# A change to a kernel

A Trainium2 kernel in raw Bass. Each change is traced through the code before it is run; then its result is given, and at the end why.

## The inputs

The reference program's inputs, by name, type and shape:

~~~text
x: float32 [2, 1024, 256]
ctx_512: float32 [2, 77, 128]
g_xattn: float32 [2]
g_ffn: float32 [2]
L0_xattn_Wq: float32 [256, 256]
L0_xattn_bq: float32 [256]
L0_xattn_Wk: float32 [128, 256]
L0_xattn_bk: float32 [256]
L0_xattn_Wv: float32 [128, 256]
L0_xattn_bv: float32 [256]
L0_ffn_w1: float32 [256, 1024]
L0_ffn_b1: float32 [1024]
L0_ffn_w2: float32 [1024, 256]
L0_ffn_b2: float32 [256]
L1_xattn_Wq: float32 [256, 256]
L1_xattn_bq: float32 [256]
L1_xattn_Wk: float32 [128, 256]
L1_xattn_bk: float32 [256]
L1_xattn_Wv: float32 [128, 256]
L1_xattn_bv: float32 [256]
L1_xattn_Wo: float32 [256, 256]
L1_xattn_bo: float32 [256]
L1_ffn_wg: float32 [256, 8]
L1_ffn_w1: float32 [8, 256, 1024]
L1_ffn_b1: float32 [8, 1024]
L1_ffn_w2: float32 [8, 1024, 256]
L1_ffn_b2: float32 [8, 256]
~~~

## The kernel

This version passes the check below. Parts that the changes do not touch are left out, as marked.

~~~python
from contextlib import ExitStack
import concourse.bass as bass
from concourse import mybir
F32 = mybir.dt.float32
F32R = mybir.dt.float32r
BF16 = mybir.dt.bfloat16
I32 = mybir.dt.int32
U32 = mybir.dt.uint32
ALU = mybir.AluOpType
ACT = mybir.ActivationFunctionType
AX_X = mybir.AxisListType.X
P = 128
# ... lines 13 to 19 left out
ROUNDS = ([(0, c) for c in range(4)] + [(1, c) for c in range(4)]
          + [(2, 0), (2, 1), (2, 2), (3, 0), (2, 3), (3, 1), (3, 2), (3, 3), (3, 4)])
PIECES = [(0, 4), (4, 4), (8, 4), (12, 2), (14, 2)]
# ... lines 23 to 26 left out
def flamingo_gated_two_layers(nc, x, ctx_512, g_xattn, g_ffn,
                              Wq0, bq0, Wk0, bk0, Wv0, bv0, w1_0, b1_0, w2_0, b2_0,
                              Wq1, bq1, Wk1, bk1, Wv1, bv1, Wo1, bo1, wg, w1, b1, w2, b2, out):
    B, S, D = x.shape
# ... lines 31 to 35 left out
    NC = NT // 4
    KD = D // P
    PAIRS = FF // (2 * P)
# ... lines 39 to 45 left out
    NB_PAIRS = NC * PAIRS
    RING = 2 * PAIRS
    BLOCKS = [(0, 0, 2), (0, 2, 2)] + [(e, 0, 4) for e in range(1, NE - 1)] + [(NE - 1, 0, 2), (NE - 1, 2, 2)]
# ... lines 49 to 57 left out
    with ExitStack() as ctx:
        def sb(name, shape, dt=F32):
            return ctx.enter_context(nc.sbuf_tensor(name, shape, dt))
        def sem(name):
            return ctx.enter_context(nc.semaphore(name))
        xr = sb("residual", [P, NT, D])
        w_hi = sb("w_hi", [P, RING, 2, 2, 256], F32R)
        w_lo = sb("w_lo", [P, RING, 2, 2, 256], F32R)
        w_raw = sb("w_raw", [P, 2, 2, 2, 256])
        xn = sb("xn", [P, 2, 4, D])
        xT_hi = sb("xT_hi", [P, 2, KD, 512], F32R)
        xT_lo = sb("xT_lo", [P, 2, KD, 512], F32R)
# ... lines 70 to 103 left out
        PS = ctx.enter_context(nc.psum_tensor("PS", [P, 8, 512], F32))
# ... lines 105 to 200 left out
        gate_bf = spare[:, 1568:1616].bitcast(BF16).rearrange("p (a k t) -> p a k t", a=3, k=2)
        b2e_bc = kv[:, 0:NE * D].rearrange("p (e d) -> p e d", e=NE)
        tg_unit = small[:, 19:20]
        b2_hl, ones_b2 = w_lo[0:33, 7, 0, 0, :], w_lo[0:33, 7, 0, 1, 0:P]
        b2_raw = b2_bc[0:33, :]
        ones_hl, bq_pad = w_hi[0:33, 7, 0, 0, 0:P], w_hi[0:33, 7, 0, 1, 0:2 * KP]
        bq_pad = bq_pad.rearrange("p (b k) -> p b k", b=2)
        bq_hl = bq_pad[:, :, 0:KEYS]
        pick_row = w_hi[:, 5, :, :, :].rearrange("p a b c -> p (a b c)").rearrange("p (r n) -> p r n", n=P)
        minus_ident = w_hi[:, 6, 1, 0, 0:P]
        bias_hl, bias_hi = w_hi[:, 6, 0, 0, 0:P], w_hi[:, 6, 0, 1, 0:P]
        gD = view(0, 2, 2, 512)
        yD = view(2048, 2, 4, D)
        tD = view(4096, 4, D)
        T = PS[:, 0:2, :]
        H = PS[:, 2:6, :].rearrange("p (s f) n -> p s f n", s=2)
        O = PS[:, 6:8, :].rearrange("p b (t d) -> p (b t) d", d=D)
        SA_pad = [PS[:, 2 + 2 * i, 0:4 * KP].rearrange("p (t n) -> p t n", t=4) for i in range(2)]
        SA = [s[:, :, 0:KEYS] for s in SA_pad]
        ATA = [PS[:, 3 + 2 * i, :] for i in range(2)]
        SC = PS[:, 2:5, :]
        AT0, AT1, PV = PS[:, 5, :], PS[:, 6, :], PS[:, 7, 0:2 * (P + HH)]
        O_last = PS[:, 1:2, 0:D]
        def turned_bank(r):
            if r in (NR - 2, NR - 1):
                return PS[:, 4 + r - NR, :].rearrange("p (k n) -> p k n", k=KD)
            return T
        def logit_columns_bank(c):
            return T[0:NE, 0, :] if c < 3 else PS[0:NE, 4, 256 * (c - 3):256 * (c - 2)]
        def logit_rows_bank(c):
            return LG if c < 3 else PS[:, 7, 288 + 16 * (c - 3):304 + 16 * (c - 3)].rearrange("p (t e) -> p t e", t=2)
        slot_sums = PS[:, 7, 0:96]
        LG = PS[:, 1, 0:4 * NE].rearrange("p (t e) -> p t e", t=4)
        def score_set(i):
            return [pair for pair in (i, 3 + i, 6 + i) if pair < HEADS // 2]
        x_loaded = [sem(f"x_loaded{c}") for c in range(NC)]
        ctx_loaded = sem("ctx_loaded")
        wq0_loaded = sem("wq0_loaded")
        b0_loaded = sem("b0_loaded")
        v0_loaded = sem("v0_loaded")
        v1_loaded = sem("v1_loaded")
        query_loaded = sem("query_loaded")
        setup_loaded = sem("setup_loaded")
        late_loaded = sem("late_loaded")
        raw_loaded = [sem(f"raw_loaded{s}") for s in range(2)]
        consts_made = sem("consts_made")
        pool_chain = sem("pool_chain")
        dve_chain = sem("dve_chain")
        act_chain = sem("act_chain")
        setup_psum = sem("setup_psum")
        ctx_copied = sem("ctx_copied")
        wqT_copied = sem("wqT_copied")
        kt_copied = sem("kt_copied")
        kw_copied = sem("kw_copied")
        v0_copied = sem("v0_copied")
        v1_psum = sem("v1_psum")
        v1_copied = sem("v1_copied")
        v1_placed = sem("v1_placed")
        bq_ready = sem("bq_ready")
        ones_ready = sem("ones_ready")
        bias_copied = sem("bias_copied")
        par_ready = sem("par_ready")
        pick_ready = sem("pick_ready")
        vblk_zeroed = sem("vblk_zeroed")
        bo_psum = sem("bo_psum")
        bo_ready = sem("bo_ready")
        keys_placed = sem("keys_placed")
        late_split = sem("late_split")
        tanh_ready = sem("tanh_ready")
        w_hi_ready = sem("w_hi_ready")
        w_lo_ready = sem("w_lo_ready")
        var_ready = sem("var_ready")
        rstd_ready = sem("rstd_ready")
        xn_ready = sem("xn_ready")
        xn_saved = [sem(f"xn_saved{s}") for s in range(2)]
        tr_ready = sem("tr_ready")
# ... lines 277 to 282 stand in the diff
        a_exp = sem("a_exp")
        a_tr = sem("a_tr")
        a_trcopied = sem("a_trcopied")
        a_pv = sem("a_pv")
        x1_ready = sem("x1_ready")
        hid_ready = sem("hid_ready")
        shift_ready = sem("shift_ready")
        bias_split = sem("bias_split")
        knot_ready = sem("knot_ready")
        gelu_ready = sem("gelu_ready")
        rise_ready = sem("rise_ready")
        weighted = sem("weighted")
        grid_ready = sem("grid_ready")
        quant_ready = sem("quant_ready")
        hhi_ready = sem("hhi_ready")
        hlo_ready = sem("hlo_ready")
        hT_used = sem("hT_used")
        half_done = sem("half_done")
        o_free = sem("o_free")
        x2_ready = sem("x2_ready")
        q_ready = sem("q_ready")
        q_copied = sem("q_copied")
        c_scores = sem("c_scores")
        c_shift = sem("c_shift")
        c_exp = sem("c_exp")
        c_trA = sem("c_trA")
        c_trB = sem("c_trB")
        c_copA = sem("c_copA")
# ... lines 311 to 319 left out
        lgT_ready = sem("lgT_ready")
# ... lines 321 to 330 left out
        idx_ready = sem("idx_ready")
# ... lines 332 to 341 left out
        NR = len(ROUNDS)
        def tiles_of(r):
            if r >= NR:
                return INPUTS[min(r - NR, NE)][1:]
# ... lines 346 to 358 left out
        def round_used(eng, r):
            s, c = ROUNDS[r] if r < NR else (4, 0)
            if s == 0:
                eng.wait_ge(a_scores, c + 1)
            elif s == 1:
                eng.wait_ge(hid_ready, PAIRS * (c + 1))
            elif s == 2:
                eng.wait_ge(q_ready, c + 1)
            elif s == 3:
                eng.wait_ge(lgT_ready, c + 1)
            else:
                eng.wait_ge(hid_ready, NB_PAIRS + PAIRS * (r - NR + 1))
        def step_of(G):
            n, p = divmod(G, PAIRS)
            e, first, count = BLOCKS[n]
            r = NR + (n if e == 0 else e + 1)
            return e, p, first, count, r
# ... lines 376 to 384 left out
        def _(sp):
# ... lines 386 to 391 left out
            def rows(src):
# ... lines 393 to 403 left out
            later(bias_rows[B1_0 - 4:B1_0 + 4, :], rows(b1_0))
            later(bias_rows[B1 - 4:B1 - 4 + 8 * NE, :], b1.rearrange("e (r p) -> (e r) p", p=P))
            for at_row, src in ((BQ1, bq1), (BK1, bk1), (BV1, bv1)):
                later(bias_rows[at_row - 4:at_row - 2, :], rows(src))
            for row in (0, 32):
                later(b1_rows[row:row + 8, :], rows(b1_0))
# ... lines 410 to 438 left out
            def place_values(j, h):
                a, b = max(KEYS * h, P * j), min(KEYS * (h + 1), P * (j + 1))
                heads = slice(HD * h, HD * h + HD)
# ... lines 442 to 466 left out
        def _(pool):
# ... lines 468 to 500 left out
            def low_parts(u, a=0, b=2):
                if a == 0:
                    pool.wait_ge(w_hi_ready, u + 1)
                ins = pool.tensor_tensor(w_lo[:, u % RING, a:b, :, :].rearrange("p a b c -> p (a b c)"),
                                         w_raw[:, u % 2, a:b, :, :].rearrange("p a b c -> p (a b c)"),
                                         w_hi[:, u % RING, a:b, :, :].rearrange("p a b c -> p (a b c)").bitcast(F32),
                                         ALU.subtract)
# ... lines 508 to 514 left out
            pool.memset(Vblk[:, :, :, 0:P], 0.0).then_inc(vblk_zeroed, 1)
            power(2)
            for c in range(1, NC):
                pool.wait_ge(a_scores, c + 1)
                low_parts(c - 1, 0, 1)
                power(c + 2)
                low_parts(c - 1, 1, 2)
            low_parts(NC - 1, 0, 1)
            low_parts(NC - 1, 1, 2)
            power(NC + 2)
            power(NC + 3)
            power(2 * NC)
            pool.wait_ge(hT_used, NB_PAIRS)
            flag = dict(allow_small_or_imprecise_dtypes=True)
            pool.iota(iota_e, pattern=[[1, NE]], base=0, channel_multiplier=0, **flag).then_inc(rt_consts, 1)
            pool.iota(tile_of, pattern=[[0, 2], [1, NT]], base=0, channel_multiplier=0, **flag).then_inc(rt_consts, 1)
            pool.iota(places, pattern=[[1, P], [0, 2]], base=0, channel_multiplier=0, **flag).then_inc(rt_consts, 1)
            pool.iota(part1, pattern=[[1, 1]], base=1, channel_multiplier=1, **flag).then_inc(rt_consts, 1)
            link(pool.memset(notfirst, 1.0))
            pool.memset(notfirst[:, :, 0:1], 0.0).then_inc(rt_consts, 1)
            for c in range(NC):
                if c + 1 < NC:
                    power(round_of(2, c + 1))
                low_parts(PAIRS + 2 * c)
                if c >= 1:
                    power(round_of(3, c - 1))
                if c == NC - 1:
                    power(round_of(3, 3))
# ... lines 543 to 553 stand in the diff
                    pool.indirect_dma_start(xn[:, (NR + i) % 2, j, :], None, normed_rows,
                                            bass.IndirectOffsetOnAxis(ap=src_idx[:, a:a + 1].bitcast(U32), axis=0),
                                            bounds_check=TOK - 1, oob_is_err=False).then_inc(gathered[i % 2][j], 16)
            def scatter(e):
                if e == 0:
                    pool.wait_ge(out_init, 16 * len(PIECES))
                else:
                    pool.wait_ge(added, 64 * e)
                for j in range(4):
                    a = 4 * e + j
                    pool.wait_ge(y_ready, a + 1)
                    pool.indirect_dma_start(out_rows,
                                            bass.IndirectOffsetOnAxis(ap=dst_idx[:, a:a + 1].bitcast(U32), axis=0),
                                            yD[:, e % 2, j, :], None, bounds_check=TOK - 1, oob_is_err=False,
                                            compute_op=ALU.add).then_inc(added, 16)
            for i in range(3):
                gather(i)
            for e in range(NE):
                if e + 3 < len(INPUTS):
                    gather(e + 3)
                scatter(e)
            pool.wait_ge(added, 64 * NE)
        @block.scalar
        def _(act):
            def link(ins, n=[0]):
                n[0] += 1
                ins.then_inc(act_chain, 1)
                act.wait_ge(act_chain, n[0])
            def x_hi(r):
                act.wait_ge(tr_ready, r + 1)
                if r >= 2:
# ... lines 585 to 590 stand in the diff
            def x_copy(r):
                act.wait_ge(tr_ready, r + 1)
                if r >= 2:
                    round_used(act, r - 2)
                act.activation((xT_even, xT_odd)[r % 2], T, ACT.Copy).then_inc(xlo_ready, 1)
            def high_parts(u):
                act.wait_ge(raw_loaded[u % 2], 32 * (u // 2 + 1))
                if u == RING - 1:
                    act.wait_ge(a_scores, NC)
                if u >= RING:
                    v = u - RING
                    act.wait_ge(hT_used, NB_PAIRS if v < PAIRS else NB_PAIRS + v + 1)
                act.activation(w_hi[:, u % RING, :, :, :].rearrange("p a b c -> p (a b c)"),
                               w_raw[:, u % 2, :, :, :].rearrange("p a b c -> p (a b c)"),
                               ACT.Copy).then_inc(w_hi_ready, 1)
            act.dma_start(ctx_sb[0:KEYS, :, :], ctx_512.rearrange("b k d -> k b d")).then_inc(ctx_loaded, 16)
            act.dma_start(wk0_sb, Wk0).then_inc(ctx_loaded, 16)
            for at_row, src in ((BK0, bk0), (BQ0, bq0)):
                act.dma_start(bias_rows0[at_row:at_row + 2, :], src.rearrange("(r p) -> r p", p=P)).then_inc(b0_loaded, 16)
            act.wait_ge(setup_psum, 1)
            act.activation(ctxT, PS[:, 2, 0:2 * KEYS].rearrange("p (b k) -> p b k", b=2), ACT.Copy).then_inc(ctx_copied, 1)
            act.wait_ge(setup_psum, 2)
            act.activation(biasT[:, 0:4], PS[:, 4, 320:324], ACT.Copy).then_inc(ctx_copied, 1)
            act.wait_ge(ctx_copied, 2)
            for m in range(KD):
                ins = act.activation(KT0[:, m, :], PS[:, 4, m * 2 * KEYS:(m + 1) * 2 * KEYS], ACT.Identity,
                                     bias=biasT[:, BK0 + m:BK0 + m + 1])
            ins.then_inc(kt_copied, 1)
            act.wait_ge(setup_psum, 3)
            act.activation(wqT, PS[:, 3, :].rearrange("p (k d) -> p k d", k=KD), ACT.Copy).then_inc(wqT_copied, 1)
# ... lines 621 to 623 left out
            act.activation(bq_hl, PS[0:33, 5, 0:2 * KEYS].rearrange("p (b k) -> p b k", b=2), ACT.Copy).then_inc(kw_copied, 1)
            act.activation(KW, PS[:, 6, 0:KD * 2 * KEYS].rearrange("p (m b k) -> p m b k", m=KD, b=2),
                           ACT.Copy).then_inc(kw_copied, 1)
# ... lines 627 to 629 left out
            act.activation(V1[0:KEYS, :, :], PS[0:KEYS, 7, :].rearrange("p (b d) -> p b d", b=2),
                           ACT.Copy).then_inc(v1_copied, 1)
# ... lines 632 to 638 left out
            def first_values():
                act.wait_ge(setup_psum, 5)
                act.wait_ge(tanh_ready, 1)
                act.activation(V0[0:KEYS, :, :], PS[0:KEYS, 6, :].rearrange("p (b d) -> p b d", b=2), ACT.Copy,
                               scale=tg[0:KEYS, 0:1]).then_inc(v0_copied, 1)
            def second_keys():
                act.wait_ge(setup_psum, 6)
                act.activation(biasT[:, 4:NBR], PS[:, 5, 320:320 + NBR - 4], ACT.Copy).then_inc(bias_copied, 1)
                act.wait_ge(bias_copied, 1)
                act.wait_ge(par_ready, 1)
                for h in range(2):
                    ins = act.activation(parbk[:, h, :], biasT[:, BK1:BK1 + KD], ACT.Copy, scale=par[:, h:h + 1])
# ... lines 651 to 656 left out
            for c in range(NC):
# ... lines 658 to 660 left out
                else:
                    x_hi(NC)
# ... lines 663 to 665 left out
                act.activation(eAT[0:KEYS, :], ATA[c % 2][0:KEYS, :], ACT.Copy).then_inc(a_trcopied, 1)
# ... lines 667 to 669 left out
            def apply(r):
                act.wait_ge(shift_ready, 1 if r < 2 * NC else 2)
                act.wait_ge(tr_ready, r - 1)
# ... lines 673 to 679 left out
            def to_grid(g):
# ... lines 681 to 683 left out
                act.activation(aB[:, g % 2, :, :], H[:, g % 2, :, :], ACT.Identity,
                               bias=small[:, 18:19]).then_inc(grid_ready, 1)
            def ffn_output(c):
                act.wait_ge(hT_used, PAIRS * (c + 1))
                act.wait_ge(tr_ready, NC + c + 2)
                act.activation(xn[:, (c + 1) % 2, :, :].bitcast(I32), O, ACT.Copy, scale=256.0).then_inc(o_free, 1)
# ... lines 690 to 694 left out
            act.activation(minus_ident, ident[:, :], ACT.Copy, scale=-1.0).then_inc(minus_ready, 1)
            act.activation(small[:, 20:21], small[:, 16:17], ACT.Gelu)
            to_grid(0)
            for g in range(NB_PAIRS + 1):
                r = NC + g // PAIRS + 1
                if g < NB_PAIRS:
# ... lines 701 to 709 left out
                    if g == PAIRS - 1:
                        act.wait_ge(bo_psum, 1)
                        act.activation(bo_bc[:, :], T[:, 0, 0:D], ACT.Copy).then_inc(bo_ready, 1)
                if g == NB_PAIRS:
                    copy_queries(0)
                if g >= 1:
# ... lines 716 to 719 left out
                    act.activation(hT_hi[:, k % 4, :, :], hB[:, k % 2, :, :].bitcast(I32), ACT.Copy,
# ... lines 721 to 723 left out
                if g < NB_PAIRS:
                    if g % PAIRS == 0:
                        x_hi(r)
# ... lines 727 to 730 left out
            def copy_logits(c):
# ... lines 732 to 735 left out
                act.activation(lgT[0:NE, 0:n], logit_columns_bank(c)[:, 0:n], ACT.Copy).then_inc(lgT_copied, 1)
            for t in range(NT + 2):
                if 1 <= t <= NT:
# ... lines 739 to 742 left out
                    act.activation(eT[:, 0:4, :], AT0.rearrange("p (j n) -> p j n", j=4),
                                   ACT.Copy).then_inc(c_copA, 1)
                    act.wait_ge(c_trB, s + 1)
                    act.activation(eT[:, 4:8, :], AT1.rearrange("p (j n) -> p j n", j=4),
                                   ACT.Copy).then_inc(c_copB, 1)
                    act.wait_ge(c_trA, 2 * s + 2)
                    n = HK - (KJ - 1) * P
                    act.activation(eT[0:n, 8:10, :], AT0[0:n, 0:2 * P].rearrange("p (j n) -> p j n", j=2),
                                   ACT.Copy).then_inc(c_copA, 1)
                c = t // 4
                if t % 4 == 2 and c + 1 < NC:
                    x_hi(round_of(2, c + 1))
                if t % 4 == 3 and c + 1 < NC:
                    copy_queries(c + 1)
                if t in (8, 12, 16):
                    x_hi(round_of(3, TURN_AT[t]))
                if t in COLUMNS_AT:
                    copy_logits(COLUMNS_AT[t])
                if t >= 2:
                    s = t - 2
                    act.wait_ge(c_ctr, s + 1)
                    act.activation(concT[:, s % 2, :, :], AT1[:, 0:256].rearrange("p (k n) -> p k n", k=2),
                                   ACT.Copy).then_inc(c_ctcopied, 1)
                if t == NT:
                    x_hi(round_of(3, 3))
                if t < NT:
                    for i, heads in enumerate((slice(0, 12), slice(12, 16))):
                        act.wait_ge(c_shift, 2 * t + 1 + i)
                        act.activation(eC[:, t % 2, heads, :], eC[:, t % 2, heads, :], ACT.Exp, scale=HD ** -0.5
                                       ).then_inc(c_exp, 1)
                    if t == 0:
                        ffn_output(NC - 1)
                    if t == 1:
                        act.wait_ge(hT_used, NB_PAIRS)
                    if t % 2 == 1:
                        high_parts(PAIRS + t // 2)
            copy_logits(2)
            copy_logits(3)
            x_hi(round_of(3, 4))
            copy_logits(4)
            act.wait_ge(rt_in, 1)
            act.activation(elog, elog, ACT.Exp).then_inc(rt_exp, 1)
# ... lines 785 to 791 stand in the diff
                if G >= 2:
                    act.wait_ge(hlo_ready, NB_PAIRS + G - 1)
                for f in range(2):
                    col = B1 + 8 * e + 2 * p + f
                    act.activation(gD[:, G % 2, f, 0:P * n], H[:, G % 2, f, 0:P * n], ACT.Gelu,
                                   bias=biasT[:, col:col + 1]).then_inc(e_gelu, 1)
                if G in INPUT_AT:
                    x_hi(NR + INPUT_AT.index(G))
                u = 2 * PAIRS + G - LAG - 1
                if 3 * PAIRS <= u < (NE + 1) * PAIRS:
                    high_parts(u)
        @block.vector
        def _(dve):
            marks = [0]
            def mark(ins):
                marks[0] += 1
                ins.then_inc(dve_chain, 1)
                return marks[0]
            def link(ins):
                dve.wait_ge(dve_chain, mark(ins))
            def stats(r):
                stage, c = ROUNDS[r]
                x_ready(dve, stage, c)
                if r >= NS:
                    dve.wait_ge(rstd_ready, r - NS + 1)
                first, n = tiles_of(r)
                for i in range(n):
                    ins = dve.bn_stats(st[:, r % 2, i, :], xr[:, first + i, :])
# ... lines 820 to 825 left out
            def apply(r):
                dve.wait_ge(rstd_ready, r + 1)
                if r >= 2:
                    dve.wait_ge(tr_ready, r - 1)
                if saves_before(r):
                    dve.wait_ge(xn_saved[r % 2], 16 * saves_before(r))
                first, n = tiles_of(r)
                for i in range(n):
                    ins = dve.tensor_scalar(xn[:, r % 2, i, :], xr[:, first + i, :],
                                            mv[:, r % NS, i, 0:1], rstd[:, r % NS, i:i + 1],
                                            ALU.subtract, ALU.mult)
                ins.then_inc(xn_ready, 1)
            def x_lo(r):
                dve.wait_ge(xhi_ready, r - NC + 1)
                n = P * tiles_of(r)[1]
                dve.tensor_tensor(xT_lo[:, r % 2, :, 0:n], turned_bank(r)[:, :, 0:n], xT_hi[:, r % 2, :, 0:n].bitcast(F32),
                                  ALU.subtract).then_inc(xlo_ready, 1)
# ... lines 843 to 857 left out
            dve.tensor_tensor(bq_hl[32:33], PS[32:33, 5, 0:2 * KEYS].rearrange("p (b k) -> p b k", b=2),
                              bq_hl[32:33].bitcast(F32),
                              ALU.subtract).then_inc(bq_ready, 1)
            apply(1)
            stats(2)
            def split_first_bias():
# ... lines 864 to 866 left out
                dve.tensor_tensor(bias_hl[32:40, :], b1_rows[32:40, :], bias_hi[32:40, :].bitcast(F32),
                                  ALU.subtract).then_inc(bias_split, 1)
            def split_queries():
# ... lines 870 to 872 left out
                dve.tensor_tensor(wq_lo[:, :, :], wq1_raw, wq_hi[:, :, :].bitcast(F32), ALU.subtract)
                dve.tensor_tensor(wg_lo[:, :, :], wg_raw[:, :, :], wg_hi[:, :, :].bitcast(F32),
                                  ALU.subtract).then_inc(late_split, 1)
            def output_units():
# ... lines 877 to 881 left out
                dve.tensor_tensor(b2_hl[32:33, :], b2_raw[32:33], b2_hl[32:33, :].bitcast(F32),
                                  ALU.subtract).then_inc(late_split, 1)
                dve.tensor_scalar(tg_unit, tg[:, 2:3], 2.0 ** -8, None, ALU.mult).then_inc(late_split, 1)
            def shifts(r, n):
                dve.wait_ge(rstd_ready, r + n)
                here = slice(r % 4, r % 4 + n)
                at = slice(r % NS, r % NS + n)
                dve.scalar_tensor_tensor(out=shift_by[:, here, :], in0=mv[:, at, :, 0], scalar=-1.0,
# ... lines 890 to 914 left out
            x_lo(NC)
# ... lines 916 to 931 left out
            def interpolate(g):
                k = kB[:, g % 2, :, :]
                dve.wait_ge(gelu_ready, 2 * (g + 1))
                dve.tensor_tensor(k, k, g0B[:, g % 2, :, :], ALU.subtract).then_inc(rise_ready, 1)
# ... lines 936 to 947 left out
            def low_half(g):
# ... lines 949 to 951 left out
                dve.scalar_tensor_tensor(out=hT_lo[:, g % 4, :, :], in0=hB[:, g % 2, :, :].bitcast(I32),
                                         scalar=2.0 ** -8, in1=hT_hi[:, g % 4, :, :].bitcast(F32),
                                         op0=ALU.mult, op1=ALU.subtract).then_inc(hlo_ready, 1)
# ... lines 955 to 1020 left out
            def take_logits(c):
                dve.wait_ge(lg_ready, c + 1)
                first, n = PIECES[c]
                dve.tensor_copy(logits[:, first:first + n, :], logit_rows_bank(c)[:, 0:n, :]).then_inc(lg_copied, 1)
            def top_two(c):
                first, n = PIECES[c]
                here = slice(first, first + n)
                dve.wait_ge(lg_copied, c + 1)
                for t in range(first, first + n):
                    ins = dve.max(top[:, t, :], logits[:, t, :])
                link(ins)
                for t in range(first, first + n):
                    ins = dve.max_index(topi[:, t, :].bitcast(U32), top[:, t, :], logits[:, t, :])
                link(ins)
                link(dve.tensor_copy(ixf[:, :, here], topi[:, here, 0:2].bitcast(U32).rearrange("p t k -> p k t")))
                if c == 0:
                    dve.wait_ge(rt_consts, 5)
                for k in range(2):
                    ins = dve.tensor_tensor(mask_bf[:, :, k, here].rearrange("p e t -> p t e"),
                                            bcast(ixf[:, k, here].unsqueeze(2), [P, n, NE]),
                                            bcast(iota_e.unsqueeze(1), [P, n, NE]), ALU.is_equal)
                return ins
            for t in range(NT + 2):
# ... lines 1044 to 1048 left out
                if t < NT:
                    if t % 4 == 1 and c + 1 < NC:
                        apply(round_of(2, c + 1))
                    if t % 4 == 2 and c + 1 < NC:
                        x_lo(round_of(2, c + 1))
                    if t in APPLY_AT:
                        apply(round_of(3, APPLY_AT[t]))
                if t in TURN_AT:
                    x_lo(round_of(3, TURN_AT[t]))
# ... lines 1058 to 1073 left out
            def last_stats(r):
                first, n = tiles_of(r)
                dve.wait_ge(rstd_ready, r - NS + 1)
                for i in range(n):
                    if i == n - 1:
                        heads_residual(first + i)
                    dve.wait_ge(x3_ready, first + i + 1)
                    ins = dve.bn_stats(st[:, r % 2, i, :], xr[:, first + i, :])
# ... lines 1082 to 1088 left out
            x_lo(r3)
# ... lines 1090 to 1094 left out
            x_lo(r4)
# ... lines 1096 to 1098 left out
            dve.tensor_tensor(elog, logits, bcast(top[:, :, 0:1], [P, NT, NE]), ALU.subtract).then_inc(rt_in, 1)
# ... lines 1100 to 1116 left out
            def rows_hot(part):
                here = slice(4 * part, 4 * part + 4)
                dve.tensor_tensor(onehotB[:, here, :, :], paired(bl[:, 8 * part:8 * part + 8], P),
# ... lines 1120 to 1122 left out
            dve.wait_ge(rt_tile, 1)
            dve.tensor_tensor(sel_tok[:, 1, :, :, :], onehotA, paired(tile_of, 32), ALU.mult).then_inc(rt_sel, 1)
            for q in range(4):
                rows_hot(q)
            dve.wait_ge(rt_exp, 1)
            link(dve.tensor_reduce(sume, elog, AX_X, ALU.add))
            link(dve.reciprocal(sume, sume))
            link(dve.tensor_tensor(elog, elog, bcast(sume.unsqueeze(2), [P, NT, NE]), ALU.mult))
            dve.wait_ge(rt_slots, 1)
            link(dve.tensor_copy(posk, PS[:, 4, 0:32]))
            link(dve.scalar_tensor_tensor(out=posk, in0=PS[:, 4, 32:64], scalar=float(P), in1=posk,
                                          op0=ALU.mult, op1=ALU.add))
            dve.tensor_scalar(src_idx[:, :], posk, 1.0, -1.0, ALU.max, ALU.add).then_inc(idx_ready, 1)
            link(dve.tensor_scalar(scr_idx, posk, 0.0, 2.0 * TOK, ALU.is_equal, ALU.mult))
            dve.wait_ge(idx_ready, 1)
            dve.tensor_tensor(dst_idx[:, :], src_idx[:, :], scr_idx, ALU.add).then_inc(idx_ready, 1)
            for k in range(2):
                m = mask_bf[:, :, k, :].rearrange("p e t -> p t e")
                link(dve.tensor_tensor(maskf.rearrange("p e k t -> p k t e")[:, k, :, :], elog, m, ALU.mult))
                link(dve.tensor_reduce(gval[:, k, :], maskf.rearrange("p e k t -> p k t e")[:, k, :, :],
                                       AX_X, ALU.add))
            link(dve.tensor_tensor(sume, gval[:, 0, :], gval[:, 1, :], ALU.add))
            link(dve.tensor_scalar(sume, sume, GATE_EPS, None, ALU.max))
            link(dve.reciprocal(sume, sume))
            link(dve.tensor_tensor(gval, gval, bcast(sume.unsqueeze(1), [P, 2, NT]), ALU.mult))
            link(dve.tensor_scalar(gval, gval, tg[:, 3:4], None, ALU.mult))
            link(dve.tensor_copy(gate_bf[:, 0, :, :], gval))
            link(dve.tensor_tensor(gleft, gval, gate_bf[:, 0, :, :], ALU.subtract))
# ... lines 1151 to 1157 stand in the diff
                                  ALU.mult).then_inc(rt_hot, 1)
            def split_hidden(G):
                k = NB_PAIRS + G
                n = P * step_of(G)[3]
                dve.wait_ge(e_gelu, 2 * (G + 1))
                dve.wait_ge(hT_used, k - 3)
                dve.tensor_copy(hT_hi[:, k % 4, :, 0:n], gD[:, G % 2, :, 0:n]).then_inc(hhi_ready, 1)
                dve.wait_ge(hhi_ready, k + 1)
                dve.tensor_tensor(hT_lo[:, k % 4, :, 0:n], gD[:, G % 2, :, 0:n],
                                  hT_hi[:, k % 4, :, 0:n].bitcast(F32), ALU.subtract).then_inc(hlo_ready, 1)
            def low_parts(u):
                dve.wait_ge(w_hi_ready, u + 1)
                dve.tensor_tensor(w_lo[:, u % RING, :, :, :].rearrange("p a b c -> p (a b c)"),
                                  w_raw[:, u % 2, :, :, :].rearrange("p a b c -> p (a b c)"),
                                  w_hi[:, u % RING, :, :, :].rearrange("p a b c -> p (a b c)").bitcast(F32),
                                  ALU.subtract).then_inc(w_lo_ready, 1)
            def expert_out(e, tiles, signal, count):
                dve.wait_ge(signal, count)
                t, w = tiles.stop - tiles.start, len(y_of)
                if w:
                    dve.wait_ge(y_ready, y_of[w - 1])
                o = O_last if e == NE - 1 and tiles.start == 3 else O[:, tiles, :]
                dve.tensor_tensor(tD[:, tiles, :], o, bcast(b2e_bc[:, e, :].unsqueeze(1), [P, t, D]),
                                  ALU.add).then_inc(sum_ready, 1)
                dve.wait_ge(sum_ready, w + 1)
                for j in range(tiles.start, tiles.stop):
                    dve.tensor_scalar(yD[:, e % 2, j, :], tD[:, j, :], slot_gate[:, 4 * e + j:4 * e + j + 1],
                                      None, ALU.mult).then_inc(y_ready, 1)
                y_of.append(4 * e + tiles.stop)
            y_of = []
            def block_done(n):
                e, first, count = BLOCKS[n]
                if n == 0:
                    dve.wait_ge(b2e_loaded, 16)
                if e >= 2 and first == 0:
                    dve.wait_ge(added, 64 * (e - 1))
                used = NB_PAIRS + PAIRS * (n + 1)
                if n < len(BLOCKS) - 1:
                    expert_out(e, slice(first, first + count), hT_used, used)
                else:
                    expert_out(e, slice(2, 3), half_done, 1)
                    expert_out(e, slice(3, 4), hT_used, used)
            for G in range(NG + LAG):
                if G < NG:
                    if G - 1 in INPUT_AT:
                        x_lo(NR + INPUT_AT.index(G - 1))
# ... lines 1204 to 1206 left out
                    if G == 6:
                        dve.wait_ge(rt_slots, 2)
                        link(dve.tensor_copy(slot_gate[:, :], slot_sums[:, 64:96]))
                        link(dve.tensor_tensor(slot_gate[:, :], slot_gate[:, :], slot_sums[:, 32:64], ALU.add))
                        dve.tensor_tensor(slot_gate[:, :], slot_gate[:, :], slot_sums[:, 0:32], ALU.add).then_inc(gates_read, 1)
                    u = 2 * PAIRS + G - LAG - 1
                    if 3 * PAIRS <= u < (NE + 1) * PAIRS:
                        low_parts(u)
                if G >= LAG and (G - LAG) % PAIRS == PAIRS - 1:
                    block_done((G - LAG) // PAIRS)
        @block.tensor
        def _(pe):
            def split_mm(o, lhs, rhs, start, stop, skip=False):
                (lh, ll), (rh, rl) = lhs, rhs
                pe.matmul(o, lh, rh, start=start, stop=False, skip_group_check=skip)
                pe.matmul(o, lh, rl, start=False, stop=False, skip_group_check=skip)
                return pe.matmul(o, ll, rh, start=False, stop=stop, skip_group_check=skip)
            def transpose_x(r):
                if r < NR:
                    pe.wait_ge(xn_ready, r + 1)
                if turned_bank(r) is T:
                    T_free()
                else:
                    pe.wait_ge(c_shift, 2 * NT)
                turned[0] += 1
                for i in range(tiles_of(r)[1]):
                    if r >= NR:
                        e = r - NR
                        pe.wait_ge(gathered[e % 2][i], 16 * sum(1 for q in range(e % 2, e + 1, 2) if INPUTS[q][2] > i))
                    for k in range(KD):
                        o, i_n = turned_bank(r)[:, k, P * i:P * i + P], xn[:, r % 2, i, P * k:P * k + P]
                        if NC < r <= 2 * NC:
                            ins = pe.matmul(o, i_n, ident[:, :], start=(i == 0), stop=False, is_transpose=True,
                                            skip_group_check=True)
# ... lines 1241 to 1246 stand in the diff
                return xT_hi[:, r % 2, k, a:a + n], xT_lo[:, r % 2, k, a:a + n]
            turned, queries, logit_chunks, logit_rows = [0], [0], [0], [0]
            def T_free():
                if turned[0]:
                    pe.wait_ge(xlo_ready, turned[0])
                if queries[0]:
                    pe.wait_ge(q_copied, KD * queries[0])
                if logit_chunks[0]:
                    pe.wait_ge(lgT_copied, logit_chunks[0])
                if logit_rows[0]:
                    pe.wait_ge(lg_copied, logit_rows[0])
            def keep_warm(bank, n):
                for _ in range(n):
                    pe.matmul(PS[:, bank, :].rearrange("p (a b) -> p a b", a=4), ones_bf[:, :],
                              bcast(ones_bf[:, :].unsqueeze(1), [P, 4, P]), start=True, stop=True)
            pe.wait_ge(consts_made, 5)
            keep_warm(4, 6)
            pe.wait_ge(ctx_loaded, 16 * N_CTX)
            for b in range(2):
                ins = pe.transpose(PS[:, 2, KEYS * b:KEYS * (b + 1)], ctx_sb[0:KEYS, b, :], ident[0:KEYS, 0:KEYS])
            ins.then_inc(setup_psum, 1)
            def keys(bank, w):
                for m in range(KD):
                    ins = pe.matmul(PS[:, bank, m * 2 * KEYS:(m + 1) * 2 * KEYS], w[:, P * m:P * m + P],
                                    ctxT.rearrange("p b k -> p (b k)"), start=True, stop=True)
                return ins
            pe.wait_ge(b0_loaded, 32)
            pe.transpose(PS[:, 4, 320:324], bias_rows0[0:4, :], ident[0:4, 0:4])
# ... lines 1275 to 1294 left out
            def attend_scores(c):
                b = c // (NC // 2)
                pe.wait_ge(xlo_ready, c + 1)
# ... lines 1298 to 1337 left out
            attend_scores(0)
            transpose_x(1)
            pe.wait_ge(v0_loaded, 16 * N_V0)
            pe.matmul(PS[0:KEYS, 6, :].rearrange("p (b d) -> p b d", b=2), ones_row[0:1, 0:KEYS],
                      bcast(bv0_row[0:1, :].unsqueeze(1), [1, 2, D]), start=True, stop=False, skip_group_check=True)
            for b in range(2):
                ins = pe.matmul(PS[0:KEYS, 6, D * b:D * b + D], ctxT[:, b, :], wv0_sb, start=False, stop=(b == 1),
                                skip_group_check=True)
            ins.then_inc(setup_psum, 1)
            attend_turn(0)
            pe.wait_ge(setup_loaded, 16 * N_LATER)
            keys(5, wk1_sb)
            pe.transpose(PS[:, 5, 320:320 + NBR - 4], bias_rows[0:NBR - 4, :], ident[0:NBR - 4, 0:NBR - 4]
                         ).then_inc(setup_psum, 1)
            for c in range(1, NC):
                attend_scores(c)
                transpose_x(c + 1)
                attend_values(c - 1)
                attend_turn(c)
            def unit_of(g):
                if g < NB_PAIRS:
                    return g % PAIRS
                e, p = step_of(g - NB_PAIRS)[0:2]
                return (e + 1) * PAIRS + p
            def hidden(g):
                if g < NB_PAIRS:
                    r, first, n = NC + g // PAIRS, 0, 4
                else:
# ... lines 1366 to 1372 stand in the diff
                elif g >= NB_PAIRS + 2:
                    pe.wait_ge(e_gelu, 2 * (g - NB_PAIRS - 1))
                if g == 0:
                    pe.wait_ge(bias_split, 1)
                    pe.wait_ge(pick_ready, 1)
                for f in range(2):
                    if g < NB_PAIRS:
                        pe.matmul(H[:, g % 2, f, :].rearrange("p (a b) -> p a b", a=4),
                                  bias_hl, bcast(pick_row[:, 2 * (g % PAIRS) + f, :].unsqueeze(1), [P, 4, P]),
# ... lines 1382 to 1389 stand in the diff
                n, p = divmod(g, PAIRS)
                pe.wait_ge(hlo_ready, g + 1)
                if p == 0 and 0 < n <= NC:
                    pe.wait_ge(o_free, n)
                elif p == 0 and n > NC:
                    pe.wait_ge(sum_ready, sums_in_front(n - NC))
                if p == 0 and g < NB_PAIRS:
                    pe.wait_ge(late_split, 2)
                    for half in range(2):
                        pe.matmul(O[:, 2 * half:2 * half + 2, :], ones_b2, bcast(b2_hl.unsqueeze(1), [33, 2, D]),
                                  start=True, stop=False, skip_group_check=True)
                tile, count = step_of(g - NB_PAIRS)[2:4] if g >= NB_PAIRS else (0, 4)
                alone = g >= NB_PAIRS + NG - PAIRS
                for i in range(tile, tile + count) if only is None else [only]:
                    for f in range(2):
                        a = P * (i - tile)
                        h = [t[:, g % 4, f, a:a + P] for t in (hT_hi, hT_lo)]
                        w = [a[:, u % RING, 1, f, :] for a in (w_hi, w_lo)]
                        first = p == 0 and f == 0 and (i % 2 == 0 or alone) and g >= NB_PAIRS
                        last = p == PAIRS - 1 and f == 1 and (i % 2 == 1 or alone)
                        ins = split_mm(O_last[:, 0, :] if alone and i == 3 else O[:, i, :], h, w, first, last, skip=True)
                    if i == 2 and g == NB_PAIRS + NG - 1:
                        ins.then_inc(half_done, 1)
                if only != 2:
                    ins.then_inc(hT_used, 1)
            def queries_of(c):
                pe.wait_ge(xlo_ready, round_of(2, c) + 1)
                T_free()
                for m in range(KD):
                    for k in range(KD):
                        w = [a[:, k, P * m:P * m + P] for a in (wq_hi, wq_lo)]
                        ins = split_mm(T[:, m, :], w, xT(round_of(2, c), k), k == 0, k == KD - 1)
                ins.then_inc(q_ready, 1)
                queries[0] += 1
            def scores(t, i):
                b = t // (NT // 2)
                here = slice(P * (t % 4), P * (t % 4) + P)
# ... lines 1427 to 1429 left out
                for pair in score_set(i):
                    m, strip = divmod(pair, 4)
                    rows = slice(32 * strip, 32 * strip + 32)
                    bank, slot = divmod(pair, 3)
                    o = SC[:, bank, 2 * KEYS * slot:2 * KEYS * slot + 2 * KEYS]
                    places.append((o.rearrange("p (h k) -> p h k", h=2), rows, m))
                for o, rows, m in places:
                    ins = pe.matmul(o, qT[rows, m, here], Kpar[rows, m, b, :, :], start=True, stop=True)
                ins.then_inc(c_scores, 1)
            def subtract_halves(r):
                pe.wait_ge(xhi_ready, r - NC + 1)
                pe.wait_ge(minus_ready, 1)
                for k in range(KD):
                    ins = pe.matmul(T[:, k, :], minus_ident, xT_hi[:, r % 2, k, :], start=False, stop=True,
# ... lines 1444 to 1473 left out
            def logits_columns(c):
                r = round_of(3, c)
                pe.wait_ge(xlo_ready, r + 1)
# ... lines 1477 to 1481 left out
                for k in range(KD):
                    ins = split_mm(logit_columns_bank(c)[:, 0:n], (wg_hi[:, k, :], wg_lo[:, k, :]), xT(r, k, 0, n),
# ... lines 1484 to 1613 left out
            transpose_x(NR)
            keep_warm(3, 5)
            for G in range(NG + LAG):
                if G < NG:
# ... lines 1618 to 1622 left out
                    if G in INPUT_AT:
                        transpose_x(NR + INPUT_AT.index(G))
# ... lines 1625 to 1651 left out
~~~

## The check

Each version is built for the chip and then run in the instruction-level simulator with its race detector on. The run must end, and the outputs must be finite and agree with the reference within bounds. A version can fail by a data race, a semaphore race, a deadlock, NaN or inf, wrong values, a read of memory that it has not written, or a refusal by the build. The simulator fills memory that was never written with NaN and refuses most reads of bytes that still belong to an earlier tile.

## Change 1, to the kernel above

~~~diff
--- before.py
+++ after.py
@@ -277,6 +277,8 @@
         minus_ready = sem("minus_ready")
         rest_ready = sem("rest_ready")
         xhi_ready = sem("xhi_ready")
+        first_turned = sem("first_turned")
+        first_hi = sem("first_hi")
         xlo_ready = sem("xlo_ready")
         a_scores = sem("a_scores")
         a_max = sem("a_max")
@@ -543,11 +545,11 @@
                 low_parts(PAIRS + 2 * c + 1)
             power(round_of(3, 4))
             def gather(i):
+                pool.wait_ge(tr_ready, NR + i - 1)
                 if i == 0:
-                    pool.wait_ge(idx_ready, 1)
                     for r in (NR, NR + 1):
                         pool.wait_ge(xn_saved[r % 2], 16 * saves_before(r))
-                pool.wait_ge(tr_ready, NR + i - 1)
+                    pool.wait_ge(idx_ready, 1)
                 e, first, count = INPUTS[i]
                 for j in range(count):
                     a = 4 * e + first + j
@@ -585,6 +587,13 @@
                     round_used(act, r - 2)
                 n = P * tiles_of(r)[1]
                 act.activation(xT_hi[:, r % 2, :, 0:n], turned_bank(r)[:, :, 0:n], ACT.Copy).then_inc(xhi_ready, 1)
+            def first_x_hi():
+                act.wait_ge(first_turned, 1)
+                round_used(act, NR - 2)
+                act.activation(xT_hi[:, NR % 2, :, 0:P], turned_bank(NR)[:, :, 0:P], ACT.Copy).then_inc(first_hi, 1)
+                act.wait_ge(tr_ready, NR + 1)
+                act.activation(xT_hi[:, NR % 2, :, P:2 * P], turned_bank(NR)[:, :, P:2 * P],
+                               ACT.Copy).then_inc(xhi_ready, 1)
             def x_rest(r):
                 act.wait_ge(rest_ready, r - NC)
                 act.activation(xT_lo[:, r % 2, :, :], T, ACT.Copy).then_inc(xlo_ready, 1)
@@ -785,7 +794,7 @@
             act.wait_ge(rt_consts, 5)
             act.wait_ge(rt_tile, 1)
             act.activation(sel_tok[:, 0, :, :, :], onehotA, ACT.Copy, scale=part1).then_inc(rt_sel, 1)
-            x_hi(NR)
+            first_x_hi()
             for G in range(NG):
                 e, p, _, n, _ = step_of(G)
                 act.wait_ge(hid_ready, NB_PAIRS + G + 1)
@@ -1151,7 +1160,15 @@
             link(dve.tensor_copy(gate_bf[:, 1, :, :], gleft))
             link(dve.tensor_tensor(gleft, gleft, gate_bf[:, 1, :, :], ALU.subtract))
             link(dve.tensor_copy(gate_bf[:, 2, :, :], gleft))
-            x_lo(NR)
+            for i in range(2):
+                here = slice(P * i, P * i + P)
+                if i == 0:
+                    dve.wait_ge(first_hi, 1)
+                else:
+                    dve.wait_ge(xhi_ready, NR - NC + 1)
+                ins = dve.tensor_tensor(xT_lo[:, NR % 2, :, here], turned_bank(NR)[:, :, here],
+                                        xT_hi[:, NR % 2, :, here].bitcast(F32), ALU.subtract)
+            ins.then_inc(xlo_ready, 1)
             def gate_selection(a):
                 dve.tensor_tensor(sel_gate[:, a, :, :, :], onehotA,
                                   paired(gate_bf[:, a, :, :].rearrange("p k t -> p (k t)"), 32),
@@ -1241,6 +1258,7 @@
                         else:
                             ins = pe.transpose(o, i_n, ident[:, :])
                     if r == NR and i < 1:
+                        ins.then_inc(first_turned, 1)
                         keep_warm(3, 3)
                 ins.then_inc(tr_ready, 1)
             def xT(r, k, a=0, n=512):
@@ -1366,7 +1384,11 @@
                     _, _, first, n, r = step_of(g - NB_PAIRS)
                     first -= INPUTS[r - NR][1]
                 u = unit_of(g)
-                pe.wait_ge(xlo_ready, r + 1)
+                rest_last = g in (0, NB_PAIRS)
+                if rest_last:
+                    pe.wait_ge(xhi_ready, r - NC + 1)
+                else:
+                    pe.wait_ge(xlo_ready, r + 1)
                 pe.wait_ge(w_lo_ready, u + 1)
                 if 2 <= g < NB_PAIRS:
                     pe.wait_ge(grid_ready, g - 1)
@@ -1382,8 +1404,18 @@
                                   start=True, stop=False)
                     for k in range(KD):
                         w = [a[:, u % RING, 0, k, P * f:P * f + P] for a in (w_hi, w_lo)]
-                        ins = split_mm(H[:, g % 2, f, 0:P * n], w, xT(r, k, P * first, P * n), k == 0 and g >= NB_PAIRS,
-                                       k == KD - 1)
+                        o, rows, first_one = H[:, g % 2, f, 0:P * n], xT(r, k, P * first, P * n), k == 0 and g >= NB_PAIRS
+                        if rest_last:
+                            for i in range(2):
+                                pe.matmul(o, w[i], rows[0], start=(first_one and i == 0), stop=False)
+                        else:
+                            ins = split_mm(o, w, rows, first_one, k == KD - 1)
+                if rest_last:
+                    pe.wait_ge(xlo_ready, r + 1)
+                    for f in range(2):
+                        for k in range(KD):
+                            ins = pe.matmul(H[:, g % 2, f, 0:P * n], w_hi[:, u % RING, 0, k, P * f:P * f + P],
+                                            xT(r, k, P * first, P * n)[1], start=False, stop=(k == KD - 1))
                 ins.then_inc(hid_ready, 1)
             def project(g, only=None):
                 u = unit_of(g)
~~~

### Trace

1. Diff, in order.
 - Two new semaphores, `first_turned` and `first_hi`.
 - `gather`: the `tr_ready` wait moves before the `xn_saved` and `idx_ready` waits.
 - New `first_x_hi`: copies T columns 0:128 and then 128:256 into `xT_hi[:, NR % 2]`, signalling `first_hi` and then `xhi_ready`.
 - ACT calls it in place of `x_hi(NR)`.
 - DVE: `x_lo(NR)` becomes two subtracts, gated by `first_hi` and `xhi_ready`, with one `xlo_ready` increment.
 - PE `transpose_x`: `first_turned` is incremented after tile 0 of round NR.
 - `hidden`: for g in (0, NB_PAIRS) the wait becomes `xhi_ready`, and the low-part matmuls move behind a later `xlo_ready` wait.

2. Constants. ROUNDS has 4+4+9 = 17 entries, so NR = 17. Ring index 7 is used and `INPUTS[min(r - NR, NE)]` serves later rounds. `PIECES` covers 16 tiles, so NT = 16 and NC = 4. PAIRS is taken as 4 (RING 8), so NB_PAIRS = 16. D = 256 fits `O`, where four tiles fill two banks, so KD = 2.

3. Gather order. For i = 0 the pool waits `tr_ready` >= 16, then the two `xn_saved`, then `idx_ready` >= 1. PE reaches the 16th `tr_ready` at `transpose_x(15)`, before the routing that makes `idx_ready`. The set of waits is the same and all still precede the first indirect DMA. For i >= 1 nothing moves. No cycle arises.

4. Do the counts hold? `tr_ready` still rises once per round; round 17 gives 18, and `first_x_hi` waits `NR + 1` = 18 before its second half. `xhi_ready` for round 17 should reach 17-4+1 = 14; only the second activation increments it, once. DVE waits 14 for its second half. `xlo_ready` still rises once for the round, to 18. `first_turned` and `first_hi` each go 0 to 1 with one incrementer. The counts close.

5. Buffer reuse in `xT_hi[:, 1]`. The old `x_hi(17)` called `round_used(act, 15)`; ROUNDS[15] is (3,3), giving `lgT_ready` >= 4. The new code calls `round_used(act, NR - 2)`, the same wait. `xT_lo[:, 1]` is written by DVE after `first_hi`, which follows that wait. Closed.

6. `hidden(0)`: r = 4, wait `xhi_ready` >= 1, then hi·hi and lo·hi, then `xlo_ready` >= 5 before the rest. The bias matmul opened the group in each f with start=True. H splits as (s f), so f = 0 is bank 2 and f = 1 is bank 3. Two open groups therefore lie in different banks, and neither first matmul clears the other's bits. The stop comes at k = 1 in the last loop. The sum holds the same three products.

7. `hidden(16)`: n = 2, banks 2 and 3. `first_one and i == 0` starts each bank once, at k = 0, and the later matmuls accumulate. Could banks 2 and 3 still be read by DVE as the turned banks of rounds 15 and 16 (`PS[:, 4 + r - NR, :]`), now that the `xlo_ready` 18 wait comes later? `logits_columns(4)` on PE already waited `xlo_ready` >= 17, which covers both subtracts. Closed by that line.

8. Does PE read a complete `xT_hi`? It waits `xhi_ready` 14, carried by the second activation. The first half was issued earlier on ACT, whose queue is strict FIFO, and the setup code likewise signals only from the last of its `KT0` activations. The printed `first_hi` wait on DVE also stands between the first half and `xlo_ready`. No fault is shown here.

9. Now the split of T. `turned_bank(17)` falls to `return T`, and `T = PS[:, 0:2, :]`. In `transpose_x(17)`, `turned_bank(r)[:, k, P * i:P * i + P]` puts tile 0 in columns 0:128 of banks 0 and 1, and tile 1 in columns 128:256 of the same two banks. Tiles split columns; k splits banks.

10. Run by hand. PE turns tile 0 (two transposes) and increments `first_turned`. It then runs `keep_warm(3, 3)` on bank 3, waits only `gathered[1 % 2 ...]`, more exactly `gathered[0][1]` since e = 0, and writes tile 1 to banks 0 and 1. ACT, after `first_turned` >= 1 and `lgT_ready` >= 4, reads columns 0:128 of banks 0 and 1. Does any line order that read against the tile 1 write? PE does not wait on `first_hi`; that name is waited on only by DVE. `gathered[0][1]` comes from a Pool DMA issued in the same loop as tile 0's DMA, with no printed wait on ACT. `keep_warm` gives time, not order. In the old code ACT read only after `tr_ready` 18, behind both tiles.

11. The bytes are disjoint, so is this harmless? The Trainium skill's page on PSUM says TensorE writing while ScalarE or VectorE accesses the same bank and quadrant collides even at disjoint columns, and that nothing in the hardware arbitrates. Both accesses cover all 128 partitions, hence the same quadrants. The kernel itself avoids this: for the last block, tile 3 goes to `O_last` in bank 1 so that DVE can read tile 2 in bank 7 after `half_done`.

12. Further unordered pairs follow from the same split. DVE's first subtract reads columns 0:128 of T after `first_hi`, unordered with PE's tile 1 write as well, and unordered with ACT's second read of columns 128:256. The latter is a read against a read in one bank, which the same page also counts as a collision.

13. Remaining operands. ACT and DVE may read PSUM, all the new outputs are SBUF slices of existing tensors, and the new DVE subtract has one PSUM input and one SBUF input. Nothing illegal. Deadlock: ACT's `first_turned` needs tile 0 only, DVE's chain needs ACT, and PE's `xlo_ready` wait comes after its `tr_ready` increment. No cycle.

14. Weighing. The arithmetic, counts and reuse close. The fault met first is the unordered PE write of tile 1 against ACT's early read in banks 0 and 1, followed by the DVE pairs. The doubt is whether the detector judges by bank or only by overlapping bytes; the care taken with `O_last` favours bank. The forecast is a PSUM bank conflict reported as a data race.

Verdict before the run: it fails with a data race (chance of passing: 21 in 100).

### Result

The version failed with a data race.

~~~text
PsumBankConflict: PSUM bank conflict (core 0): PE WRITE(PS) and the earlier Activation READ(PS) both use PSUM bank 0, partitions 0-31, and nothing orders them: the earlier instruction is Activation instruction #269 and engine PE is only synchronized with Activation instructions through #268.
Prior Instruction I-1187 : ACT Activation wait:S[lgT_ready]>=4 out=[dt.float32r@xT_hi_set+1024:[[2048, 128], [512, 2], [1, 128]]] in=[dt.float32@PS_set:[[4096, 128], [512, 2], [1, 128]], 0, 1, 0] func=ActivationFunctionType.Copy  update:S[first_hi]++1
Current Instruction I-4915 :  PE Matmult wait:S[gathered0_1]>=16 out=[dt.float32@PS_set+128:[[4096, 128], [1, 128]]] in=[dt.float32@ident_set:[[128, 128], [1, 128]], dt.float32@xn_set+1280:[[2048, 128], [1, 128]]] start_tensor_calc=True stop_tensor_calc=True is_transpose=True tile_size=(128, 128) tile_position=(0, 0) 
~~~

## Trying a fix

Step 10 found it: ACT I-1187 (first_hi, #269) reads bank 0; PE I-4915, held only by gathered0_1, writes PS+128 there, synchronized through #268. Repair must separate the two tiles' banks, covering step 12's pairs. Exchanging k and tile within T does so without waits.

~~~diff
--- before.py
+++ after.py
@@ -230,4 +230,6 @@
         def logit_rows_bank(c):
             return LG if c < 3 else PS[:, 7, 288 + 16 * (c - 3):304 + 16 * (c - 3)].rearrange("p (t e) -> p t e", t=2)
+        def first_tile(i):
+            return T[:, i, 0:KD * P].rearrange("p (k n) -> p k n", k=KD)
         slot_sums = PS[:, 7, 0:96]
         LG = PS[:, 1, 0:4 * NE].rearrange("p (t e) -> p t e", t=4)
@@ -591,7 +593,7 @@
                 act.wait_ge(first_turned, 1)
                 round_used(act, NR - 2)
-                act.activation(xT_hi[:, NR % 2, :, 0:P], turned_bank(NR)[:, :, 0:P], ACT.Copy).then_inc(first_hi, 1)
+                act.activation(xT_hi[:, NR % 2, :, 0:P], first_tile(0), ACT.Copy).then_inc(first_hi, 1)
                 act.wait_ge(tr_ready, NR + 1)
-                act.activation(xT_hi[:, NR % 2, :, P:2 * P], turned_bank(NR)[:, :, P:2 * P],
+                act.activation(xT_hi[:, NR % 2, :, P:2 * P], first_tile(1),
                                ACT.Copy).then_inc(xhi_ready, 1)
             def x_rest(r):
@@ -1167,5 +1169,5 @@
                 else:
                     dve.wait_ge(xhi_ready, NR - NC + 1)
-                ins = dve.tensor_tensor(xT_lo[:, NR % 2, :, here], turned_bank(NR)[:, :, here],
+                ins = dve.tensor_tensor(xT_lo[:, NR % 2, :, here], first_tile(i),
                                         xT_hi[:, NR % 2, :, here].bitcast(F32), ALU.subtract)
             ins.then_inc(xlo_ready, 1)
@@ -1253,4 +1255,6 @@
                     for k in range(KD):
                         o, i_n = turned_bank(r)[:, k, P * i:P * i + P], xn[:, r % 2, i, P * k:P * k + P]
+                        if r == NR:
+                            o = first_tile(i)[:, k, :]
                         if NC < r <= 2 * NC:
                             ins = pe.matmul(o, i_n, ident[:, :], start=(i == 0), stop=False, is_transpose=True,
~~~

Tile 0 now fills bank 0 and tile 1 bank 1. PE's tile 1 write and ACT's second read therefore miss the bank that ACT's first copy and DVE's first subtract read; first_hi, tr_ready and xhi_ready order each bank's own accesses. Counts and T_free stay as they were, and xT_hi keeps its layout. The remaining risk is hidden(16), whose earlier start may expose a left-out reader of banks 2 and 3. Chance of passing: 85 in 100.

The patched version passed the check.

The run confirms that one bank per tile cures the reported fault and adds no wait; the patched version was not run on a chip. It gives up no overlap and keeps every part of the change. The forecast's list of orders omits one: `act.wait_ge(first_turned, 1)` puts tile 0's write in front of ACT's first read. Its "must" is too strict: a PE wait, in front of tile 1's write, on a signal from DVE's first subtract would order the same accesses within shared banks; that was not run. The pass reports no conflict from the earlier start of `hidden(16)`, but no run tested that hunk alone.

## Why change 1 failed

The deciding rule is that two engines on one bank and quadrant need an order even at disjoint columns. The Trainium skill's PSUM page states it, and the check applies it by bank. Before the change `x_hi(NR)` made ACT wait for both tiles of the round, so no read of T could meet a transpose of it. A chip can be harmed: the page measured a TensorE write colliding with a ScalarE read, giving error 1004 and wrong reads. Whether `keep_warm` would have kept the two apart in time is not run.

The trace in hindsight. The forecast was right. Steps 9 to 11 decided it and hold. Step 2's "PAIRS is taken as 4" rests on left-out lines, but nothing in the finding needs it. The result settles step 14's doubt: the detector judges by bank. Step 12's further pairs follow from the printed lines, but no run reported them, since the check stopped earlier; the patched version lacks them, because tiles 0 and 1 lie in banks 0 and 1.

To carry over. When a change signals a reader after part of a PSUM tensor is written, work out which banks the remaining writes hit; disjoint columns in one bank and quadrant still need an order between the engines.
